# A change to a kernel

A Trainium2 kernel in raw Bass for eight cores. Each change is traced through the code before it is run; then its result is given, and at the end why.

## The inputs

The reference program's inputs, by name, type and shape, before any split over the cores:

~~~text
L0_attn_hidden_states: float32 [4, 2048, 2048]
L0_attn_w_q: float32 [128, 2048]
L0_attn_w_k: float32 [128, 2048]
L0_attn_w_v: float32 [128, 2048]
L0_attn_w_o: float32 [2048, 128]
L0_attn_gate: float32 [1]
L0_attn_M: float32 [128, 128]
L0_attn_z: float32 [128]
L0_ffn_w_gate: float32 [8192, 2048]
L0_ffn_w_up: float32 [8192, 2048]
L0_ffn_w_down: float32 [2048, 8192]
~~~

## The kernel

This version passes the check below. Parts that the changes do not touch are left out, as marked.

~~~python
import numpy as np
import concourse.bass as bass
import concourse.mybir as mybir
from concourse.bass_utils import run_bass_kernel_spmd
from contextlib import ExitStack
F32 = mybir.dt.float32
BF16 = mybir.dt.bfloat16
F16 = mybir.dt.float16
F8 = mybir.dt.float8e4
U16 = mybir.dt.uint16
Alu = mybir.AluOpType
Act = mybir.ActivationFunctionType
Axis = mybir.AxisListType
B, S, H, D, I = 4, 2048, 2048, 128, 8192
T = 1024
HT = T // 2
NC = H // 128
NG = I // 2048
EPS_ATT = 1e-6
EPS_LN = 1e-5
W_UNIT = 2.0 ** -14
A_UNIT = 2.0 ** -6
W_MAX = 6.0 * W_UNIT
A_MAX = 7.5 * A_UNIT
ROUND_512 = 1.5 * 2.0 ** 32
STICKY = 2.0 ** 110
TINY = 2.0 ** -100
SILU_SCALE = 2.0 ** 16
Y_SCALE = 2.0 ** 32
EXP_BITS = 0x7F80
ALL_BITS = 0x7FFF
KV_ORDER = (0, 1, 4, 5, 2, 3, 6, 7)
def units():
    order = [("gu", 0, t) for t in range(NC)]
    for g in range(NG):
        if g + 1 < NG:
            order += [("gu", g + 1, t) for t in range(NC)]
        order += [("dn", g, j) for j in range(NC // 2)]
    return order
UNITS = units()
NU = len(UNITS)
def gu_index(v):
    if 0 <= v < NU and UNITS[v][0] == "gu":
        return UNITS[v][1] * NC + UNITS[v][2]
    return None
def dn_index(v):
    if 0 <= v < NU and UNITS[v][0] == "dn":
        return (UNITS[v][1] * (NC // 2) + UNITS[v][2]) * 4
    return None
def gu_unit(n):
    return [v for v in range(NU) if gu_index(v) == n][0]
def dn_unit(e):
    return [v for v in range(NU) if dn_index(v) == e - e % 4][0]
LAST = (NG - 1) * NC * 2
DN_ALL = NG * NC * 2
def part_buffer(e):
    return (e // 2) % 2
def part_uses(e, b):
    return sum(1 for k in range(0, e - e % 2, 2) if part_buffer(k) == b)
def slots_to_quantize(u):
    if not 0 <= u < NU:
        return []
    kind, g, t = UNITS[u]
    if kind == "gu" and g > 0:
        return [(g - 1) * NC + t]
    if kind == "dn" and g == NG - 2:
        return [(NG - 1) * NC + 2 * t, (NG - 1) * NC + 2 * t + 1]
    return []
def build_program():
    nc = bass.Bass("TRN2", target_bir_lowering=False)
    xown = nc.dram_tensor("xown", [NC, 128, T], F32, kind="ExternalInput").ap()
    xprev = nc.dram_tensor("xprev", [NC, 128, T], F32, kind="ExternalInput").ap()
    wqA = nc.dram_tensor("wqA", [128, H], F32, kind="ExternalInput").ap()
    wkA = nc.dram_tensor("wkA", [128, H], F32, kind="ExternalInput").ap()
    wvA = nc.dram_tensor("wvA", [128, H], F32, kind="ExternalInput").ap()
    woA = nc.dram_tensor("woA", [128, H], F32, kind="ExternalInput").ap()
    Mm = nc.dram_tensor("Mm", [D, D], F32, kind="ExternalInput").ap()
    zv = nc.dram_tensor("zv", [D, 1], F32, kind="ExternalInput").ap()
    gate = nc.dram_tensor("gate", [128, 1], F32, kind="ExternalInput").ap()
    cflag = nc.dram_tensor("cflag", [128, 1], F32, kind="ExternalInput").ap()
    umask = nc.dram_tensor("umask", [128, 128], F32, kind="ExternalInput").ap()
    identf = nc.dram_tensor("identf", [128, 128], F32, kind="ExternalInput").ap()
    swapf = nc.dram_tensor("swapf", [128, 128], F32, kind="ExternalInput").ap()
    onesh = nc.dram_tensor("onesh", [128, 128], F32, kind="ExternalInput").ap()
    wgA = nc.dram_tensor("wgA", [NG, NC, 128, H], F32, kind="ExternalInput").ap()
    wuA = nc.dram_tensor("wuA", [NG, NC, 128, H], F32, kind="ExternalInput").ap()
    wdA = nc.dram_tensor("wdA", [NG, NC, 128, H], F32, kind="ExternalInput").ap()
    yout = nc.dram_tensor("y", [8, 128, H], F32, kind="ExternalOutput").ap()
    resd = nc.dram_tensor("resd", [NC // 2, 128, 8, 2, 128], F32, kind="Internal").ap()
    with ExitStack() as st:
        sem = lambda n: st.enter_context(nc.semaphore(n))
        sb = lambda n, shp, dt=F32: st.enter_context(nc.sbuf_tensor(n, shp, dt))
        XQ = sb("XQ", [128, NC * T], BF16)
        INTER = sb("INTER", [128, NC * T])
        IQ = sb("IQ", [128, NC * T], BF16)
        WST = [sb("WST0", [128, 4096]), sb("WST1", [128, 4096])]
        ABS = sb("ABS", [128, 4096], BF16)
        Y16 = sb("Y16", [128, 4096], F16)
        WQ = [sb("WQ0", [128, 4096], BF16), sb("WQ1", [128, 4096], BF16)]
        YB = sb("YB", [128, 2 * HT])
        IM = sb("IM", [128, 4 * T], BF16)
        IABS, IRUN, IEM, IINV = (IM[:, i * T:(i + 1) * T] for i in range(4))
        Q8 = sb("Q8", [128, T], F8)
        AM = [sb("AM0", [128, 256], BF16), sb("AM1", [128, 256], BF16)]
        AMX = sb("AMX", [128, 256], BF16)
        WEM = sb("WEM", [128, 256], BF16)
        WINV = sb("WINV", [128, 256], BF16)
        swapb = sb("swapb", [128, 128], BF16)
        bank = [st.enter_context(nc.psum_tensor(f"bank{i}", [128, 512], F32)) for i in range(8)]
        psP, psI = bank[6], bank[7]
        kvbank = lambda k: bank[k % 4][:, (k // 4) * 256:(k // 4 + 1) * 256]
        rbank = (bank[3], bank[4], bank[5], bank[7])
        turn_bank = lambda n: (bank[0], bank[3], bank[4], bank[5])[n % 4] if n < NC + 8 else psI
        islot = lambda t: INTER[:, t * T:(t + 1) * T]
        ihalf = lambda t, hf: INTER[:, t * T + hf * HT:t * T + (hf + 1) * HT]
        ps = lambda p: bank[p % 6]
        psG = lambda n, hf: ps(4 * gu_unit(n) + 2 * hf)
        psU = lambda n, hf: ps(4 * gu_unit(n) + 2 * hf + 1)
        psD = lambda e: ps(4 * dn_unit(e) + e % 4)
        hi_of = lambda ap: ap.bitcast(BF16).rearrange("p (n two) -> p n two", two=2)[:, :, 1]
        lo16 = lambda ap: ap.bitcast(U16).rearrange("p (n two) -> p n two", two=2)[:, :, 0]
        lobf = lambda ap: ap.bitcast(BF16).rearrange("p (n two) -> p n two", two=2)[:, :, 0]
        wtile = lambda v, i: WST[v % 2][:, i * 2048:(i + 1) * 2048]
        pair3 = lambda ap: ap.rearrange("p (i c m) -> p i c m", i=2, m=128)
        part = [YB[:], IM[:, 0:2 * T].bitcast(F32)]
        ypair = lambda e: part[part_buffer(e)]
        ypart = lambda e: ypair(e)[:, (e % 2) * HT:(e % 2 + 1) * HT]
        words = lambda a, n: IQ[:, 2 * a:2 * (a + n)].bitcast(F32)
        halfs = lambda a, n: IQ[:, 2 * a:2 * a + n]
        mwords = lambda a, n: IM[:, 2 * a:2 * (a + n)].bitcast(F32)
        mhalfs = lambda a, n: IM[:, 2 * a:2 * a + n]
        wat = [INTER[:, (8 + 2 * i) * T:(10 + 2 * i) * T] for i in range(4)]
        xbf = lambda c: XQ[:, c * T:(c + 1) * T]
        wkv, wqb, wob = IM, halfs(0, 2048), halfs(1024, 2048)
        sqT, skT = words(2048, 1024), words(3072, 1024)
        zeros = halfs(2048, 512)
        skm = [words(4096 + 128 * k, 128) for k in range(8)]
        v1m = [words(5120 + 130 * k, 129) for k in range(8)]
        mzs = [words(6160 + 258 * i, 258) for i in range(2)]
        psk = [words(6676 + 128 * i, 128) for i in range(2)]
        pv1 = [words(6932 + 130 * i, 129) for i in range(2)]
        xsum = words(6676, 1024)
        wsum, wmean = words(7700, 1), words(7701, 1)
        exq = [words(512 * i, 512) for i in range(2)]
        obf = halfs(0, 1024)
        msk = [mwords(128 * i, 128) for i in range(2)]
        mout = mwords(256, 128)
        obt = [mhalfs(384 + 64 * i, 128) for i in range(2)]
        den, rec, rgs = mwords(512, 2), mwords(514, 2), mwords(516, 2)
        mhi = [mhalfs(520 + 256 * i, 512) for i in range(2)]
        mlo = [mhalfs(1032 + 256 * i, 512) for i in range(2)]
        lsq = [words(a, 512) for a in (2048, 3072, 4096, 5120)]
        rstd = [words(2560, 512), words(4608, 512)]
        var = [words(3584, 512), words(5640, 512)]
        umask_s, onesh_s, swapf_s, ident_s = (YB[:, 128 * i:128 * (i + 1)] for i in range(4))
        gate_s, cflag_s, gs = YB[:, 512:513], YB[:, 513:514], YB[:, 514:516]
        identb = YB[:, 516:580].bitcast(BF16)
        negb = YB[:, 580:644].bitcast(BF16)
        pex = [YB[:, 644 + 128 * i:772 + 128 * i] for i in range(2)]
        turned = [words(a, 512) for a in (0, 512, 1024, 1536, 6656, 7168)]
        yt = INTER[:].rearrange("p (j k m) -> p j k m", k=8, m=256)
        sums = YB[:, 512:640]
        ysum = lambda k, s, j: sums[:, k * 16 + s * 8 + j:k * 16 + s * 8 + j + 1]
        junk = [YB[:, 256 * i:256 * (i + 1)] for i in range(2)]
        tot = [YB[:, 640 + 16 * b:644 + 16 * b] for b in range(4)]
        avg = [YB[:, 644 + 16 * b:648 + 16 * b] for b in range(4)]
        fvar = [YB[:, 648 + 16 * b:650 + 16 * b] for b in range(4)]
        fstd = [YB[:, 650 + 16 * b:652 + 16 * b] for b in range(4)]
        off = YB[:, 704:712]
        yres = [words(2048 * k, 2048) for k in range(4)] + [WST[k // 2][:, (k % 2) * 2048:(k % 2 + 1) * 2048] for k in range(4)]
        d_const = sem("d_const")
        d_turn = [sem(f"d_turn{i}") for i in range(6)]
        d_wat = [sem(f"d_wat{i}") for i in range(4)]
        d_x = [sem(f"d_x{c}") for c in range(NC)]
        d_w = [[sem(f"d_w{s}{i}") for i in range(2)] for s in range(2)]
        d_acc = [sem(f"d_acc{i}") for i in range(2)]
        d_rl = [sem(f"d_rl{j}") for j in range(NC // 2)]
        d_out = sem("d_out")
        wat_cast, w_sum, w_mean, cst_bf, neg_set, zero_set, gate_sig, gate_two = (
            sem("wat_cast"), sem("w_sum"), sem("w_mean"), sem("cst_bf"), sem("neg_set"), sem("zero_set"), sem("gate_sig"), sem("gate_two"))
        xp_cast, pkv_chunk, pk_exp, pk_min, pk_sig, pv_cp, s_mm, s_cp = (
            sem("xp_cast"), sem("pkv_chunk"), sem("pk_exp"), sem("pk_min"), sem("pk_sig"), sem("pv_cp"),
            sem("s_mm"), sem("s_cp"))
        v_ones, x_cast, x_add, x_mean, m_hi, m_lo, qk_mm, qk_exp, qk_min, qk_sig = (
            sem("v_ones"), sem("x_cast"), sem("x_add"), sem("x_mean"), sem("m_hi"), sem("m_lo"),
            sem("qk_mm"), sem("qk_exp"), sem("qk_min"), sem("qk_sig"))
        kv_mm, k_exp, k_min, k_sig, v_cp = sem("kv_mm"), sem("k_exp"), sem("k_min"), sem("k_sig"), sem("v_cp")
        a_mm, a_msk, st_mm, st_add, o_mm, o_den, o_rec, o_rg, o_mem, o_out, o_tr, o_cp = (
            sem("a_mm"), sem("a_msk"), sem("st_mm"), sem("st_add"), sem("o_mm"), sem("o_den"), sem("o_rec"),
            sem("o_rg"), sem("o_mem"), sem("o_out"), sem("o_tr"), sem("o_cp"))
        r_mm, r_ev, r_sq, ln_sum, ln_var, ln_rec, ln_std, ln_nrm = (
            sem("r_mm"), sem("r_ev"), sem("r_sq"), sem("ln_sum"), sem("ln_var"), sem("ln_rec"),
            sem("ln_std"), sem("ln_nrm"))
        x_abs, x_run, x_perm, x_max, x_em, x_inv, xq_y, xq_c, xq_o = (
            sem("x_abs"), sem("x_run"), sem("x_perm"), sem("x_max"), sem("x_em"), sem("x_inv"),
            sem("xq_y"), sem("xq_c"), sem("xq_o"))
        w_abs, w_stk, w_l1, w_l2, w_l3, w_am, w_perm, w_max, w_em, w_inv, w_y, w_mag, w_clip, w_q = (
            sem("w_abs"), sem("w_stk"), sem("w_l1"), sem("w_l2"), sem("w_l3"), sem("w_am"), sem("w_perm"),
            sem("w_max"), sem("w_em"), sem("w_inv"), sem("w_y"), sem("w_mag"), sem("w_clip"), sem("w_q"))
        gu_mm, i_silu, i_mul, i_abs, i_run, i_perm, i_max, i_em, i_inv = (
            sem("gu_mm"), sem("i_silu"), sem("i_mul"), sem("i_abs"), sem("i_run"), sem("i_perm"), sem("i_max"),
            sem("i_em"), sem("i_inv"))
        iq_y, iq_c, iq_o = sem("iq_y"), sem("iq_c"), sem("iq_o")
        dn_mm, dn_cp, dn_add = sem("dn_mm"), sem("dn_cp"), sem("dn_add")
        t_mm, t_cp = sem("t_mm"), sem("t_cp")
        y_sq, y_tot, y_avg, y_msq, y_var, y_rec, y_std, y_off, y_nrm_s, y_nrm_v = (
            sem("y_sq"), sem("y_tot"), sem("y_avg"), sem("y_msq"), sem("y_var"), sem("y_rec"), sem("y_std"),
            sem("y_off"), sem("y_nrm_s"), sem("y_nrm_v"))
        def multiplied(h, v):
            if gu_index(v) is not None:
                h.wait_ge(gu_mm, 2 * gu_index(v) + 2)
            else:
                h.wait_ge(dn_mm, dn_index(v) + 4)
        def down_read(h, n):
            h.wait_ge(dn_cp, min(n, LAST))
            if n > LAST:
                h.wait_ge(dn_add, 2 * (n - LAST))
        def bank_read(h, p):
            if p >= 0:
                if gu_index(p // 4) is not None:
                    h.wait_ge(i_mul, 2 * gu_index(p // 4) + (p % 4) // 2 + 1)
                else:
                    down_read(h, dn_index(p // 4) + p % 4 + 1)
        with nc.Block() as blk:
            @blk.sync
            def _(h):
                def load(v, i):
                    kind, g, t = UNITS[v]
                    if kind == "gu":
                        src = (wgA, wuA)[i][g, t]
                    else:
                        src = wdA[g, 2 * t + i]
                    if v >= 2:
                        h.wait_ge(w_y, 2 * (v - 2) + i + 1)
                    h.dma_start(out=wtile(v, i), in_=src).then_inc(d_w[v % 2][i], 16)
                def load_xp(c):
                    if c >= 8:
                        h.wait_ge(wat_cast, (c - 8) // 2 + 1)
                    h.dma_start(out=islot(c), in_=xprev[c]).then_inc(d_x[c], 16)
                h.dma_start(out=wat[0], in_=wkA).then_inc(d_wat[0], 16)
                h.dma_start(out=wat[1], in_=wvA).then_inc(d_wat[1], 16)
                load_xp(0)
                load_xp(1)
                h.dma_start(out=umask_s, in_=umask).then_inc(d_const, 16)
                h.dma_start(out=onesh_s, in_=onesh).then_inc(d_const, 16)
                h.dma_start(out=swapf_s, in_=swapf).then_inc(d_const, 16)
                h.dma_start(out=ident_s, in_=identf).then_inc(d_const, 16)
                h.dma_start(out=gate_s, in_=gate).then_inc(d_const, 16)
                h.dma_start(out=cflag_s, in_=cflag).then_inc(d_const, 16)
                for i in range(2):
                    h.dma_start(out=mzs[i][:, 0:128], in_=Mm).then_inc(d_const, 16)
                    h.dma_start(out=mzs[i][:, 128:129], in_=zv).then_inc(d_const, 16)
# ... lines 253 to 270 left out
                for n in range(2 * NC):
                    h.wait_ge(t_cp, n + 1)
                    c, hf = n % NC, n // NC
                    h.dma_start(out=resd[c // 2][:, 4 * hf:4 * hf + 4, c % 2, :],
                                in_=turned[n % 6].rearrange("p (k m) -> p k m", m=128)).then_inc(d_turn[n % 6], 16)
                for v in range(5, NU):
                    for i in range(2):
                        load(v, i)
                    if UNITS[v - 4][0] == "dn" and UNITS[v - 4][1] == NG - 2:
                        j = UNITS[v - 4][2]
                        e = (NG - 2) * NC * 2 + 4 * j
                        h.wait_ge(iq_y, (NG - 1) * NC + 2 * j + 2)
                        for k in (e, e + 2):
                            h.wait_ge(d_acc[part_buffer(k)], 16 * (part_uses(k, part_buffer(k)) + 1))
                        h.dma_start(out=yt[:, j], in_=resd[j].rearrange("p k i m -> p k (i m)")).then_inc(d_rl[j], 16)
                for n in range(16):
                    k, i = n // 2, n % 2
                    if k % 2 == 0:
                        h.wait_ge(y_nrm_s, k + i + 1)
                    else:
                        h.wait_ge(y_nrm_v, k + i)
                    h.dma_start(out=yout[k][:, i * T:(i + 1) * T], in_=yres[k][:, i * T:(i + 1) * T]).then_inc(d_out, 16)
                h.wait_ge(d_out, 16 * 16)
            @blk.tensor
            def _(h):
                def perm_weights(v):
                    h.wait_ge(w_am, v + 1)
                    if v >= 1:
                        h.wait_ge(w_max, v)
                    h.matmul(psP[:, (v % 2) * 256:(v % 2 + 1) * 256], swapb[:], AM[v % 2][:],
                             start=True, stop=True).then_inc(w_perm, 1)
                def perm_x(hf):
                    h.wait_ge(x_run, (hf + 1) * (NC - 1))
                    if hf > 0:
                        h.wait_ge(x_max, hf)
                    h.matmul(psI[:], swapb[:], IRUN[:, hf * HT:(hf + 1) * HT], start=True, stop=True).then_inc(x_perm, 1)
                def perm_inter(g, hf):
                    h.wait_ge(i_run, (g + 1) * (NC - 1))
                    if hf > 0 or g > 0:
                        h.wait_ge(i_max, 2 * g + hf)
                    h.matmul(psI[:], swapb[:], IRUN[:, hf * HT:(hf + 1) * HT], start=True, stop=True).then_inc(i_perm, 1)
                def turn(n):
                    c, hf = n % NC, n // NC
                    tb = turn_bank(n)
                    h.wait_ge(ln_nrm, n + 1)
                    if n >= NC + 8:
                        h.wait_ge(t_cp, n)
                    elif n >= 4:
                        h.wait_ge(t_cp, n - 3)
                    for q in range(4):
                        mm = h.transpose(tb[:, q * 128:(q + 1) * 128], ihalf(c, hf)[:, q * 128:(q + 1) * 128], ident_s)
                    mm.then_inc(t_mm, 1)
                def clear_kv():
                    for k in range(4):
                        h.matmul(bank[k][:], zeros[:, 0:128], zeros, start=True, stop=False)
# ... lines 326 to 328 left out
                for c in range(NC):
                    h.wait_ge(xp_cast, c + 1)
                    for k in range(8):
                        mm = h.matmul(kvbank(k), xbf(c)[:, k * 128:(k + 1) * 128], wkv[:, c * 256:(c + 1) * 256],
                                      start=False, stop=(c == NC - 1 and k >= 4))
                    mm.then_inc(pkv_chunk, 1)
                    if c == 7:
# ... lines 336 to 346 left out
                for c in range(NC):
# ... lines 348 to 355 left out
                    for k in range(8):
                        mm = h.matmul(kvbank(k), xbf(c)[:, k * 128:(k + 1) * 128], wkv[:, c * 256:(c + 1) * 256],
                                      start=False, stop=(c == NC - 1 and k >= 4))
                mm.then_inc(kv_mm, 1)
                h.wait_ge(qk_sig, 4)
# ... lines 361 to 363 left out
                for k in range(8):
                    sl = slice(k * 128, (k + 1) * 128)
                    h.wait_ge(k_sig, KV_ORDER.index(k) + 1)
                    h.wait_ge(v_cp, KV_ORDER.index(k) + 1)
# ... lines 368 to 431 left out
                for c in range(NC):
                    h.wait_ge(xq_o, c + 1)
                    for n, hf in ((0, 0), (0, 1), (1, 0)):
# ... lines 435 to 438 left out
                        if c == NC - 1:
                            mm.then_inc(gu_mm, 1)
                    if c < 8:
                        turn(NC + 8 + c)
                bank_read(h, 1)
                for c in range(NC):
                    xs = XQ[:, c * T + HT:c * T + 2 * HT]
                    h.matmul(psG(1, 1)[:], WQ[1][:, c * 128:(c + 1) * 128], xs, start=(c == 0), stop=(c == NC - 1))
                    mm = h.matmul(psU(1, 1)[:], WQ[1][:, 2048 + c * 128:2048 + (c + 1) * 128], xs,
                                  start=(c == 0), stop=(c == NC - 1))
                mm.then_inc(gu_mm, 1)
                for v in range(2, NU):
                    kind, g, t = UNITS[v]
                    wq = WQ[v % 2]
                    after_group = kind is not None and v > 0 and UNITS[v - 1][0] == "gu" and UNITS[v - 1][2] == NC - 1
                    h.wait_ge(w_q, v + 1)
                    if kind == "gu":
                        n = gu_index(v)
                        for hf in range(2):
                            bank_read(h, 4 * v + 2 * hf - 5)
                            for c in range(NC):
# ... lines 460 to 464 left out
                                if c == NC - 1:
                                    mm.then_inc(gu_mm, 1)
                                if hf == 1 and c == 1 and after_group:
                                    perm_inter(UNITS[v - 1][1], 0)
                                if hf == 1 and c == 8 and after_group:
                                    perm_inter(UNITS[v - 1][1], 1)
                                if hf == 1 and c == NC - 1 and v + 2 < NU:
                                    perm_weights(v + 2)
                    else:
                        e0 = dn_index(v)
                        src = IQ if g < NG - 1 else XQ
                        w3 = pair3(wq[:])
                        for b in range(4):
# ... lines 478 to 481 left out
                            for q in range(2):
                                k = 2 * b + q
                                dst = psD(e)[:, q * 256:(q + 1) * 256].rearrange("p (i m) -> p i m", i=2)
                                for c in range(NC):
                                    mm = h.matmul(dst, src[:, c * T + k * 128:c * T + (k + 1) * 128], w3[:, :, c, :],
                                                  start=(c == 0), stop=(c == NC - 1))
                                    if b == 2 and after_group and (q, c) == (0, 4):
                                        perm_inter(UNITS[v - 1][1], 0)
                                    if b == 2 and after_group and (q, c) == (1, 8):
                                        perm_inter(UNITS[v - 1][1], 1)
                                if b == 3 and q == 0 and v + 2 < NU:
                                    perm_weights(v + 2)
                            mm.then_inc(dn_mm, 1)
            @blk.scalar
            def _(h):
                def weight_abs(v, i):
                    h.wait_ge(d_w[v % 2][i], 16 * (v // 2 + 1))
                    if v >= 1:
                        h.wait_ge(w_am, v)
                    h.activation(ABS[:, i * 2048:(i + 1) * 2048], hi_of(wtile(v, i)), Act.Abs).then_inc(w_abs, 1)
                def weight_sticky(v, i):
                    h.activation(lobf(wtile(v, i)), lo16(wtile(v, i)), Act.Copy, scale=STICKY).then_inc(w_stk, 1)
                def silu(n, hf):
                    h.wait_ge(gu_mm, 2 * n + hf + 1)
                    if n >= NC:
                        h.wait_ge(iq_y, n - NC + 1)
                    elif n == 0 and hf == 0:
                        h.wait_ge(xq_y, NC)
                    h.activation(ihalf(n % NC, hf), psG(n, hf)[:], Act.Silu, scale=SILU_SCALE).then_inc(i_silu, 1)
                def inter_abs(n):
                    g, t = n // NC, n % NC
                    h.wait_ge(i_mul, 2 * n + 2)
                    if t == 0:
                        if g == 0:
                            h.wait_ge(x_inv, 2)
                        else:
                            h.wait_ge(i_inv, g)
                        if g >= 2:
                            h.wait_ge(d_acc[1], 16 * part_uses((g - 1) * 2 * NC, 1))
                        dst = IRUN
                    else:
                        if n >= 2:
                            h.wait_ge(i_run, g * (NC - 1) + t - 1)
                        if t == 1 and g >= 2:
                            h.wait_ge(d_acc[1], 16 * part_uses((g - 1) * 2 * NC, 1))
                        dst = IABS
                    h.activation(dst[:], hi_of(islot(t)), Act.Abs).then_inc(i_abs, 1)
                def down_copy(e):
                    h.wait_ge(dn_mm, e + 1)
                    b, g = part_buffer(e), e // (2 * NC)
                    if part_uses(e, b) > 0:
                        h.wait_ge(d_acc[b], 16 * part_uses(e, b))
                    if b == 1:
                        h.wait_ge(i_run, (g + 2) * (NC - 1))
                        h.wait_ge(i_inv, g + 2)
                    h.activation(ypart(e), psD(e)[:], Act.Copy, scale=Y_SCALE).then_inc(dn_cp, 1)
                def y_square(e):
                    j, b = (e - LAST) // 4, (e - LAST) % 4
                    if e == LAST:
                        h.wait_ge(d_acc[0], 16 * part_uses(LAST, 0))
                    for k in (2 * b, 2 * b + 1):
                        h.wait_ge(dn_add, 8 * j + k + 1)
                        if 8 * j + k >= 2:
                            h.wait_ge(y_sq, 8 * j + k - 1)
                        h.activation(junk[k % 2], yt[:, j, k, :], Act.Square, accum_out=ysum(k, 1, j)).then_inc(y_sq, 1)
                def turn_copy(n):
                    h.wait_ge(t_mm, n + 1)
                    if n >= 6:
                        h.wait_ge(d_turn[n % 6], 16 * (n // 6))
                    elif n < 4:
                        h.wait_ge(r_mm, 2 * NC)
                    h.activation(turned[n % 6], turn_bank(n)[:], Act.Copy).then_inc(t_cp, 1)
                def cast_xp(c):
                    h.wait_ge(d_x[c], 16)
                    h.activation(xbf(c), islot(c), Act.Copy).then_inc(xp_cast, 1)
                def square(n):
                    h.wait_ge(r_ev, n + 1)
                    if n >= 4:
                        h.wait_ge(ln_sum, n - 3)
                    h.activation(lsq[n % 4], ihalf(n % NC, n // NC), Act.Square).then_inc(r_sq, 1)
                def root(hf):
                    h.wait_ge(ln_rec, hf + 1)
                    h.activation(rstd[hf], var[hf], Act.Sqrt).then_inc(ln_std, 1)
                def norm_abs(hf, c):
                    n = hf * NC + c
                    h.wait_ge(ln_nrm, n + 1)
                    if c == 0:
                        dst = IRUN[:, hf * HT:(hf + 1) * HT]
                    else:
                        if c >= 3:
                            h.wait_ge(x_run, hf * (NC - 1) + c - 2)
                        elif hf > 0:
                            h.wait_ge(x_run, NC - 1)
                        dst = IABS[:, (c % 2) * HT:(c % 2 + 1) * HT]
                    h.activation(dst, hi_of(ihalf(c, hf)), Act.Abs).then_inc(x_abs, 1)
# ... lines 577 to 654 left out
                for v in range(3, NU + 2):
                    w, u = v - 2, v - 1
                    last = dn_index(w) is not None and dn_index(w) >= LAST
                    if gu_index(w) is not None:
                        silu(gu_index(w), 1)
                    elif dn_index(w) is not None and not last:
                        down_copy(dn_index(w) + 2)
                    if v + 1 < NU:
                        weight_abs(v + 1, 0)
                    if gu_index(w) is not None:
                        inter_abs(gu_index(w))
                    elif dn_index(w) is not None and not last:
                        down_copy(dn_index(w) + 3)
                    if v + 1 < NU:
                        weight_abs(v + 1, 1)
                    if gu_index(u) is not None:
                        silu(gu_index(u), 0)
                    elif dn_index(u) is not None and dn_index(u) < LAST:
                        down_copy(dn_index(u))
                    if last and w < NU - 1:
                        y_square(dn_index(w))
                        y_square(dn_index(w) + 1)
                    if v + 1 < NU:
                        weight_sticky(v + 1, 0)
                    if dn_index(u) is not None and dn_index(u) < LAST:
                        down_copy(dn_index(u) + 1)
                    if last and w < NU - 1:
                        y_square(dn_index(w) + 2)
                    if v + 1 < NU:
                        weight_sticky(v + 1, 1)
                    if last and w < NU - 1:
                        y_square(dn_index(w) + 3)
                y_square(DN_ALL - 4)
                for b in range(4):
# ... lines 689 to 692 left out
                    h.wait_ge(y_off, b + 1)
                    h.wait_ge(iq_o, NG * NC)
                    for i in range(2):
                        h.activation(yres[2 * b][:, i * T:(i + 1) * T].rearrange("p (j m) -> p j m", m=256),
# ... lines 697 to 699 left out
            def _(h):
                def tree1(v):
                    a = pair3(ABS[:])
                    h.wait_ge(w_abs, 2 * v + 2)
                    h.tensor_tensor(a[:, :, 0:8], a[:, :, 0:8], a[:, :, 8:16], Alu.max).then_inc(w_l1, 1)
                def tree2(v):
                    a = pair3(ABS[:])
                    h.wait_ge(w_l1, v + 1)
                    h.tensor_tensor(a[:, :, 0:4], a[:, :, 0:4], a[:, :, 4:8], Alu.max).then_inc(w_l2, 1)
                def tree3(v):
                    a = pair3(ABS[:])
                    h.wait_ge(w_l2, v + 1)
                    h.tensor_tensor(a[:, :, 0:2], a[:, :, 0:2], a[:, :, 2:4], Alu.max).then_inc(w_l3, 1)
                def tree4(v):
                    a = pair3(ABS[:])
                    h.wait_ge(w_l3, v + 1)
                    if v >= 2:
                        h.wait_ge(w_max, v - 1)
                        h.wait_ge(w_perm, v - 1)
                    h.tensor_tensor(AM[v % 2][:].rearrange("p (i m) -> p i m", m=128), a[:, :, 0], a[:, :, 1],
                                    Alu.max).then_inc(w_am, 1)
                def weight_max(v):
                    h.wait_ge(w_perm, v + 1)
                    h.scalar_tensor_tensor(AMX[:], AM[v % 2][:], TINY, psP[:, (v % 2) * 256:(v % 2 + 1) * 256],
                                           Alu.max, Alu.max).then_inc(w_max, 1)
                def weight_pow(v):
                    h.wait_ge(w_max, v + 1)
                    if v > 0:
                        h.wait_ge(w_q, v)
                    h.tensor_scalar(WINV[:].bitcast(U16), AMX[:].bitcast(U16), ALL_BITS, EXP_BITS,
                                    Alu.bitwise_xor, Alu.bitwise_and).then_inc(w_inv, 1)
                    h.tensor_single_scalar(WEM[:].bitcast(U16), AMX[:].bitcast(U16), EXP_BITS,
                                           Alu.bitwise_and).then_inc(w_em, 1)
                def weight_div(v, i):
                    h.wait_ge(w_inv, v + 1)
                    h.wait_ge(w_stk, 2 * v + i + 1)
                    inv = WINV[:, i * 128:(i + 1) * 128].unsqueeze(1).broadcast_to([128, NC, 128])
                    h.scalar_tensor_tensor(Y16[:, i * 2048:(i + 1) * 2048].rearrange("p (c m) -> p c m", m=128),
                                           wtile(v, i).rearrange("p (c m) -> p c m", m=128), W_UNIT * 2.0, inv,
                                           Alu.mult, Alu.mult).then_inc(w_y, 1)
                def weight_round(v):
                    h.wait_ge(w_y, 2 * v + 2)
                    h.tensor_scalar(Y16[:].bitcast(U16), Y16[:].bitcast(U16), ROUND_512, -ROUND_512,
                                    Alu.add, Alu.add).then_inc(w_mag, 1)
                def weight_clip(v):
                    h.wait_ge(w_mag, v + 1)
                    h.tensor_scalar(Y16[:], Y16[:], W_MAX, -W_MAX, Alu.min, Alu.max).then_inc(w_clip, 1)
                def weight_mul(v):
                    h.wait_ge(w_clip, v + 1)
                    h.wait_ge(w_em, v + 1)
                    if v >= 2:
                        multiplied(h, v - 2)
                    em = WEM[:].rearrange("p (i m) -> p i m", m=128).unsqueeze(2).broadcast_to([128, 2, NC, 128])
                    h.tensor_tensor(pair3(WQ[v % 2][:]), pair3(Y16[:]), em, Alu.mult).then_inc(w_q, 1)
                def x_scale(hf):
                    sl = slice(hf * HT, (hf + 1) * HT)
                    h.wait_ge(x_perm, hf + 1)
                    h.scalar_tensor_tensor(IRUN[:, sl], IRUN[:, sl], TINY, psI[:], Alu.max, Alu.max).then_inc(x_max, 1)
                    h.wait_ge(x_max, hf + 1)
                    h.tensor_single_scalar(IEM[:, sl].bitcast(U16), IRUN[:, sl].bitcast(U16), EXP_BITS,
                                           Alu.bitwise_and).then_inc(x_em, 1)
                    h.tensor_scalar(IINV[:, sl].bitcast(U16), IRUN[:, sl].bitcast(U16), ALL_BITS, EXP_BITS,
                                    Alu.bitwise_xor, Alu.bitwise_and).then_inc(x_inv, 1)
                def x_div(c):
                    h.wait_ge(x_inv, 2)
                    if c > 0:
                        h.wait_ge(xq_c, c)
                    h.scalar_tensor_tensor(Q8[:], islot(c), A_UNIT * 2.0, IINV[:], Alu.mult, Alu.mult,
                                           saturate=False).then_inc(xq_y, 1)
                def x_clip(c):
                    h.wait_ge(xq_y, c + 1)
                    h.tensor_scalar(xbf(c), Q8[:], A_MAX, -A_MAX, Alu.min, Alu.max).then_inc(xq_c, 1)
                def x_mul(c):
                    h.wait_ge(xq_c, c + 1)
                    h.wait_ge(x_em, 2)
                    h.tensor_tensor(xbf(c), xbf(c), IEM[:], Alu.mult).then_inc(xq_o, 1)
                def inter_scale(g):
                    for hf in range(2):
                        sl = slice(hf * HT, (hf + 1) * HT)
                        h.wait_ge(i_perm, 2 * g + hf + 1)
                        h.scalar_tensor_tensor(IRUN[:, sl], IRUN[:, sl], TINY, psI[:], Alu.max,
                                               Alu.max).then_inc(i_max, 1)
                    h.wait_ge(i_max, 2 * g + 2)
                    if g > 0:
                        h.wait_ge(iq_o, NC * g)
                    else:
                        h.wait_ge(xq_o, NC)
                    h.tensor_single_scalar(IEM[:].bitcast(U16), IRUN[:].bitcast(U16), EXP_BITS,
# ... lines 788 to 790 left out
                def inter_dst(k):
                    return (XQ if k // NC == NG - 1 else IQ)[:, (k % NC) * T:(k % NC + 1) * T]
                def inter_div(k):
                    h.wait_ge(i_inv, k // NC + 1)
                    if k > 0:
                        h.wait_ge(iq_c, k)
                    h.scalar_tensor_tensor(Q8[:], islot(k % NC), A_UNIT * 2.0, IINV[:], Alu.mult, Alu.mult,
                                           saturate=False).then_inc(iq_y, 1)
                def inter_clip(k):
                    g, t = k // NC, k % NC
                    h.wait_ge(iq_y, k + 1)
                    if t == 0 and 1 <= g < NG - 1:
                        h.wait_ge(dn_mm, 2 * NC * g)
                    if t == 0 and g == NG - 1:
                        h.wait_ge(gu_mm, 2 * NC * NG)
                    h.tensor_scalar(inter_dst(k), Q8[:], A_MAX, -A_MAX, Alu.min, Alu.max).then_inc(iq_c, 1)
                def inter_mul(k):
                    h.wait_ge(iq_c, k + 1)
                    h.wait_ge(i_em, k // NC + 1)
                    h.tensor_tensor(inter_dst(k), inter_dst(k), IEM[:], Alu.mult).then_inc(iq_o, 1)
                def mul(n, hf):
                    dst = ihalf(n % NC, hf)
                    h.wait_ge(i_silu, 2 * n + hf + 1)
                    h.tensor_tensor(dst, dst, psU(n, hf)[:], Alu.mult).then_inc(i_mul, 1)
                def run_max(n):
                    g, t = n // NC, n % NC
                    if t == 0:
                        return
                    h.wait_ge(i_abs, n + 1)
                    if t > 1:
                        h.wait_ge(i_run, g * (NC - 1) + t - 1)
                    h.tensor_tensor(IRUN[:], IRUN[:], IABS[:], Alu.max).then_inc(i_run, 1)
                def y_add(e):
                    j, b = (e - LAST) // 4, (e - LAST) % 4
                    h.wait_ge(dn_mm, e + 1)
                    h.wait_ge(d_rl[j], 16)
                    if e == LAST:
                        h.wait_ge(d_acc[0], 16 * part_uses(LAST, 0))
                    for q in range(2):
                        k = 2 * b + q
                        h.scalar_tensor_tensor(yt[:, j, k, :], psD(e)[:, q * 256:(q + 1) * 256], Y_SCALE, yt[:, j, k, :],
                                               Alu.mult, Alu.add, accum_out=ysum(k, 0, j)).then_inc(dn_add, 1)
                def y_statistics(b):
                    h.wait_ge(y_sq, 8 * (NC // 2) - 6 + 2 * b)
                    h.wait_ge(dn_add, 8 * (NC // 2) - 6 + 2 * b)
                    h.tensor_reduce(tot[b], sums[:, 32 * b:32 * (b + 1)].rearrange("p (r j) -> p r j", j=8), Axis.X,
                                    Alu.add).then_inc(y_tot, 1)
                    h.wait_ge(y_tot, b + 1)
                    h.tensor_single_scalar(avg[b], tot[b], 1.0 / H, Alu.mult).then_inc(y_avg, 1)
# ... lines 840 to 842 left out
                    h.wait_ge(y_msq, b + 1)
                    h.scalar_tensor_tensor(fvar[b], square, EPS_LN, tot[b][:, 0:2], Alu.add, Alu.subtract).then_inc(y_var, 1)
                    h.wait_ge(y_var, b + 1)
                    h.reciprocal(fvar[b], fvar[b]).then_inc(y_rec, 1)
                def y_result(b):
                    h.wait_ge(y_std, b + 1)
                    h.scalar_tensor_tensor(off[:, b:b + 1], avg[b][:, 0:1], -1.0, fstd[b][:, 0:1], Alu.mult,
                                           Alu.mult).then_inc(y_off, 1)
                    k = 2 * b + 1
                    for i in range(2):
                        h.tensor_scalar(yres[k][:, i * T:(i + 1) * T].rearrange("p (j m) -> p j m", m=256),
                                        yt[:, 4 * i:4 * i + 4, k, :], avg[b][:, 2:3], fstd[b][:, 1:2], Alu.subtract,
                                        Alu.mult).then_inc(y_nrm_v, 1)
                def quantize(v):
                    weight_max(v)
                    weight_pow(v)
                    weight_div(v, 0)
                    weight_div(v, 1)
                    weight_round(v)
                    weight_clip(v)
                def tree(v):
                    tree1(v)
                    tree2(v)
                    tree3(v)
                    tree4(v)
                def kv_sigma(i):
                    k = KV_ORDER[i]
                    h.wait_ge(k_exp, i + 1)
                    h.tensor_single_scalar(pex[i % 2], pex[i % 2], 1.0, Alu.min).then_inc(k_min, 1)
                    h.wait_ge(k_min, i + 1)
                    h.scalar_tensor_tensor(skm[k], kvbank(k)[:, 0:128], 0.0, pex[i % 2], Alu.max, Alu.add).then_inc(k_sig, 1)
                def scan(k):
                    pa, po = bank[4 + k % 2], bank[6 + k % 2]
# ... lines 876 to 881 left out
                    if k < 7:
# ... lines 883 to 885 left out
                        h.tensor_tensor(mzs[(k + 1) % 2][:, 129:258], mzs[k % 2][:, 129:258], pa[:, 256:385],
                                        Alu.add).then_inc(st_add, 1)
                    h.wait_ge(o_mm, k + 1)
                    h.tensor_single_scalar(den, po[:, 128:258:129], EPS_ATT, Alu.add).then_inc(o_den, 1)
                    h.wait_ge(o_den, k + 1)
                    h.reciprocal(rec, den).then_inc(o_rec, 1)
# ... lines 892 to 898 left out
                    h.scalar_tensor_tensor(obt[k % 2], po[:, 129:257], rgs[:, 1:2], mout, Alu.mult,
                                           Alu.add).then_inc(o_out, 1)
                def mean_low(hf):
                    h.wait_ge(m_hi, hf + 1)
                    h.tensor_tensor(mlo[hf], bank[1 + hf][:], mhi[hf], Alu.subtract).then_inc(m_lo, 1)
                def variance(hf):
                    h.wait_ge(ln_sum, (hf + 1) * NC)
                    h.tensor_single_scalar(var[hf], bank[1 + hf][:], EPS_LN, Alu.add).then_inc(ln_var, 1)
                    h.wait_ge(ln_var, hf + 1)
                    h.reciprocal(var[hf], var[hf]).then_inc(ln_rec, 1)
                def norm_run(hf, c):
                    n, sl = hf * (NC - 1) + c, slice(hf * HT, (hf + 1) * HT)
                    h.wait_ge(x_abs, hf * NC + c + 1)
                    if c > 1:
                        h.wait_ge(x_run, n - 1)
                    h.tensor_tensor(IRUN[:, sl], IRUN[:, sl], IABS[:, (c % 2) * HT:(c % 2 + 1) * HT],
                                    Alu.max).then_inc(x_run, 1)
# ... lines 916 to 929 left out
                h.wait_ge(gate_sig, 1)
                h.tensor_scalar(gs[:, 1:2], gs[:, 0:1], -1.0, 1.0, Alu.mult, Alu.add).then_inc(gate_two, 1)
                tree(0)
                quantize(0)
# ... lines 934 to 936 left out
                h.wait_ge(d_wat[3], 16)
                h.tensor_reduce(wsum, wat[3], Axis.X, Alu.add).then_inc(w_sum, 1)
                h.wait_ge(w_sum, 1)
                h.tensor_single_scalar(wmean, wsum, 1.0 / H, Alu.mult).then_inc(w_mean, 1)
# ... lines 941 to 945 left out
                for k in range(8):
# ... lines 947 to 951 left out
                    h.scalar_tensor_tensor(psk[k % 2], kvbank(k)[:, 0:128], 0.0, pex[k % 2], Alu.max,
                                           Alu.add).then_inc(pk_sig, 1)
                h.wait_ge(s_mm, 8)
                h.tensor_single_scalar(mzs[0][:, 129:258], bank[4][:, 0:129], cflag_s, Alu.mult).then_inc(s_cp, 1)
                for c in range(1, NC):
# ... lines 957 to 959 left out
                    for hf in range(2):
                        acc_x = xsum[:, hf * HT:(hf + 1) * HT]
                        if c > 1:
                            h.wait_ge(x_add, 2 * (c - 2) + hf + 1)
                        h.tensor_tensor(acc_x, ihalf(0, hf) if c == 1 else acc_x, ihalf(c, hf), Alu.add).then_inc(x_add, 1)
                for n in range(4):
                    dst = (sqT, skT)[n % 2][:, (n // 2) * HT:(n // 2 + 1) * HT]
                    h.wait_ge(qk_exp, n + 1)
                    h.tensor_single_scalar(exq[n % 2], exq[n % 2], 1.0, Alu.min).then_inc(qk_min, 1)
                    h.wait_ge(qk_min, n + 1)
                    h.scalar_tensor_tensor(dst, bank[4 + n][:], 0.0, exq[n % 2], Alu.max, Alu.add).then_inc(qk_sig, 1)
                h.wait_ge(gate_two, 1)
                for i in range(4):
# ... lines 973 to 980 left out
                for n in range(2 * NC):
                    dst = ihalf(n % NC, n // NC)
                    h.wait_ge(r_mm, n + 1)
                    h.tensor_tensor(dst, dst, rbank[n % 4][:], Alu.add).then_inc(r_ev, 1)
                tree(2)
                quantize(2)
# ... lines 987 to 1009 left out
                for v in range(3, NU + 2):
                    w, u = v - 2, v - 1
                    slots = slots_to_quantize(u)
                    group_ends = gu_index(w) is not None and gu_index(w) % NC == NC - 1
                    if gu_index(w) is not None:
                        mul(gu_index(w), 1)
                    if group_ends:
# ... lines 1017 to 1024 left out
                            tree2(v + 1)
                        inter_scale(gu_index(w) // NC)
                        if v + 1 < NU:
                            tree3(v + 1)
                        for k in slots[:1]:
                            inter_div(k)
                        if v + 1 < NU:
                            tree4(v + 1)
                        for k in slots[:1]:
                            inter_clip(k)
                        if v < NU:
                            weight_round(v)
                        for k in slots[:1]:
                            inter_mul(k)
                        for k in slots[1:]:
                            inter_div(k)
                        if v < NU:
                            weight_clip(v)
                        for k in slots[1:]:
                            inter_clip(k)
                        if v < NU:
                            weight_mul(v)
                        for k in slots[1:]:
                            inter_mul(k)
                    else:
                        if v < NU:
                            weight_max(v)
                        for k in slots[:1]:
                            inter_div(k)
                        if v < NU:
                            weight_pow(v)
                        for k in slots[:1]:
                            inter_clip(k)
                        if v < NU:
                            weight_div(v, 0)
                        if dn_index(w) is not None and dn_index(w) >= LAST and w < NU - 1:
                            y_add(dn_index(w) + 3)
                        for k in slots[:1]:
                            inter_mul(k)
                        for k in slots[1:]:
                            inter_div(k)
                        if v + 1 < NU:
                            tree1(v + 1)
                        for k in slots[1:]:
                            inter_clip(k)
                        if v < NU:
                            weight_div(v, 1)
                        if v + 1 < NU:
                            tree2(v + 1)
                        if gu_index(w) is not None:
                            run_max(gu_index(w))
                        for k in slots[1:]:
                            inter_mul(k)
                        if v + 1 < NU:
                            tree3(v + 1)
                        if v < NU:
                            weight_round(v)
                        if v + 1 < NU:
                            tree4(v + 1)
                        if v < NU:
                            weight_clip(v)
                            weight_mul(v)
                    if gu_index(u) is not None:
                        mul(gu_index(u), 0)
                    elif dn_index(u) is not None and LAST <= dn_index(u) and u < NU - 1:
                        for e in range(dn_index(u), dn_index(u) + 3):
                            y_add(e)
                y_add(DN_ALL - 4)
                for b in range(4):
                    y_statistics(b)
                    if b < 3:
                        y_add(DN_ALL - 3 + b)
                    y_result(b)
            @blk.gpsimd
            def _(h):
                for i in range(6):
                    h.wait_ge(d_turn[i], 16 * len(range(i, 2 * NC, 6)))
                for e in range(0, LAST, 2):
                    j, b = (e // 4) % (NC // 2), (e // 2) % 2
                    if e >= 2 * NC and j == 0 and b == 0:
                        for i in range(2):
                            h.wait_ge(d_acc[i], 16 * part_uses(e, i))
                    h.wait_ge(dn_cp, e + 2)
                    h.dma_start(out=resd[j][:, 4 * b:4 * b + 4].rearrange("p k i m -> p (k i m)"), in_=ypair(e),
                                accum_op=Alu.add).then_inc(d_acc[b], 16)
    return nc
_NC_CACHE = [None]
def rows_of_h(a):
    a = a.reshape((64, 2, 16) + a.shape[1:])
    return np.moveaxis(a, (2, 1, 0), (0, 1, 2)).reshape((16, 128) + a.shape[3:])
def kernel(L0_attn_hidden_states, L0_attn_w_q, L0_attn_w_k, L0_attn_w_v, L0_attn_w_o,
           L0_attn_gate, L0_attn_M, L0_attn_z, L0_ffn_w_gate, L0_ffn_w_up, L0_ffn_w_down):
    f = lambda a: np.asarray(a, dtype=np.float32)
    x = f(L0_attn_hidden_states).reshape(B * S, H)
    xT = [np.ascontiguousarray(rows_of_h(x[c * T:(c + 1) * T].T)) for c in range(8)]
    proj = lambda w: np.ascontiguousarray(rows_of_h(f(w).T).transpose(1, 0, 2).reshape(128, H))
    wqA, wkA, wvA = proj(L0_attn_w_q), proj(L0_attn_w_k), proj(L0_attn_w_v)
    woA = np.ascontiguousarray(rows_of_h(f(L0_attn_w_o)).transpose(2, 0, 1).reshape(128, H))
    Mm = np.ascontiguousarray(f(L0_attn_M))
    zz = np.ascontiguousarray(f(L0_attn_z).reshape(D, 1))
    gate = np.ascontiguousarray(np.broadcast_to(f(L0_attn_gate).reshape(1, 1), (128, 1)))
    def up_tiles(w):
        w = f(w).reshape(NG, 64, 2, 16, 64, 2, 16)
        return np.ascontiguousarray(w.transpose(0, 3, 5, 4, 6, 2, 1)).reshape(NG, NC, 128, H)
    def down_tiles(w):
        w = f(w).reshape(64, 2, 16, NG, 64, 2, 16)
        return np.ascontiguousarray(w.transpose(3, 2, 5, 4, 6, 1, 0)).reshape(NG, NC, 128, H)
    wgA, wuA, wdA = up_tiles(L0_ffn_w_gate), up_tiles(L0_ffn_w_up), down_tiles(L0_ffn_w_down)
    umask = np.ascontiguousarray(np.triu(np.ones((128, 128), dtype=np.float32)))
    ident = np.eye(128, dtype=np.float32)
    swap = np.ascontiguousarray(np.roll(ident, 64, axis=0))
    onesh = np.full((128, 128), 1.0 / H, dtype=np.float32)
    zeros_x = np.zeros((NC, 128, T), dtype=np.float32)
    cf1 = np.ones((128, 1), dtype=np.float32)
    cf0 = np.zeros((128, 1), dtype=np.float32)
    if _NC_CACHE[0] is None:
        _NC_CACHE[0] = build_program()
    nc = _NC_CACHE[0]
    in_maps = []
    for c in range(8):
        in_maps.append({
            "xown": xT[c], "xprev": xT[c - 1] if c % 2 == 1 else zeros_x,
            "wqA": wqA, "wkA": wkA, "wvA": wvA, "woA": woA, "Mm": Mm, "zv": zz, "gate": gate,
            "cflag": cf1 if c % 2 == 1 else cf0, "umask": umask, "identf": ident, "swapf": swap, "onesh": onesh,
            "wgA": wgA, "wuA": wuA, "wdA": wdA,
        })
    res = run_bass_kernel_spmd(nc, in_maps, core_ids=list(range(8)))
    out = []
    for r in res.results:
        y = np.asarray(r["y"]).reshape(T, 16, 2, 64)
        out.append(y.transpose(0, 3, 2, 1).reshape(T, H))
    return np.concatenate(out, axis=0).reshape(B, S, H)
~~~

## The check

Each version is built for the chip and then run in the instruction-level simulator with its race detector on. The run must end, and the outputs must be finite and agree with the reference within bounds. A version can fail by a data race, a semaphore race, a deadlock, NaN or inf, wrong values, a read of memory that it has not written, or a refusal by the build. The simulator fills memory that was never written with NaN and refuses most reads of bytes that still belong to an earlier tile.

## Change 1, to the kernel above

~~~diff
--- before.py
+++ after.py
@@ -87,6 +87,7 @@
     wdA = nc.dram_tensor("wdA", [NG, NC, 128, H], F32, kind="ExternalInput").ap()
     yout = nc.dram_tensor("y", [8, 128, H], F32, kind="ExternalOutput").ap()
     resd = nc.dram_tensor("resd", [NC // 2, 128, 8, 2, 128], F32, kind="Internal").ap()
+    partd = nc.dram_tensor("partd", [NG - 2, NC // 2, 128, 8, 2, 128], F32, kind="Internal").ap()
     with ExitStack() as st:
         sem = lambda n: st.enter_context(nc.semaphore(n))
         sb = lambda n, shp, dt=F32: st.enter_context(nc.sbuf_tensor(n, shp, dt))
@@ -174,6 +175,7 @@
         d_x = [sem(f"d_x{c}") for c in range(NC)]
         d_w = [[sem(f"d_w{s}{i}") for i in range(2)] for s in range(2)]
         d_acc = [sem(f"d_acc{i}") for i in range(2)]
+        d_def = sem("d_def")
         d_rl = [sem(f"d_rl{j}") for j in range(NC // 2)]
         d_out = sem("d_out")
         wat_cast, w_sum, w_mean, cst_bf, neg_set, zero_set, gate_sig, gate_two = (
@@ -1097,16 +1099,30 @@
                     y_result(b)
             @blk.gpsimd
             def _(h):
-                for i in range(6):
-                    h.wait_ge(d_turn[i], 16 * len(range(i, 2 * NC, 6)))
                 for e in range(0, LAST, 2):
-                    j, b = (e // 4) % (NC // 2), (e // 2) % 2
-                    if e >= 2 * NC and j == 0 and b == 0:
+                    g, j, b = e // (2 * NC), (e // 4) % (NC // 2), (e // 2) % 2
+                    rows = slice(4 * b, 4 * b + 4)
+                    h.wait_ge(dn_cp, e + 2)
+                    if g < NG - 2:
+                        h.dma_start(out=partd[g, j][:, rows].rearrange("p k i m -> p (k i m)"),
+                                    in_=ypair(e)).then_inc(d_acc[b], 16)
+                    else:
+                        h.wait_ge(d_def, 16 * ((NG - 2) * (NC // 2)))
+                        h.dma_start(out=resd[j][:, rows].rearrange("p k i m -> p (k i m)"), in_=ypair(e),
+                                    accum_op=Alu.add).then_inc(d_acc[b], 16)
+                    if g < NG - 2 and e % (2 * NC) == 2 * NC - 2:
+                        if g == 0:
+                            for i in range(6):
+                                h.wait_ge(d_turn[i], 16 * len(range(i, 2 * NC, 6)))
                         for i in range(2):
-                            h.wait_ge(d_acc[i], 16 * part_uses(e, i))
-                    h.wait_ge(dn_cp, e + 2)
-                    h.dma_start(out=resd[j][:, 4 * b:4 * b + 4].rearrange("p k i m -> p (k i m)"), in_=ypair(e),
-                                accum_op=Alu.add).then_inc(d_acc[b], 16)
+                            h.wait_ge(d_acc[i], 16 * (part_uses(e, i) + (1 if part_buffer(e) == i else 0)))
+                        for k in range(NC // 2):
+                            h.wait_ge(gu_mm, 2 * ((g + 2) * NC + 2 * k) + 1)
+                            if g > 0:
+                                h.wait_ge(d_def, 16 * ((g - 1) * (NC // 2) + k + 1))
+                            h.dma_start(out=resd[k].rearrange("p k i m -> p (k i m)"),
+                                        in_=partd[g, k].rearrange("p k i m -> p (k i m)"),
+                                        accum_op=Alu.add, max_dma_last_dim=8192).then_inc(d_def, 16)
     return nc
 _NC_CACHE = [None]
 def rows_of_h(a):
~~~

### Trace

1. Hunks in order.
 - Hunk 1 adds the DRAM tensor `partd`, shape [2, 8, 128, 8, 2, 128] F32 (NG = 4, NC = 16).
 - Hunk 2 adds one semaphore, `d_def`.
 - Hunk 3 rewrites the gpsimd block. The `d_turn` waits move to the end of group 0. Groups 0 and 1 store `ypair(e)` to `partd`. Group 2 accumulates to `resd` after a wait on `d_def`. At the end of groups 0 and 1, eight DRAM-to-DRAM accumulates go from `partd[g, k]` to `resd[k]`, each incrementing `d_def`. The old wait on both `d_acc` at the start of a group is removed.

2. Shapes. LAST = 3*32 = 96, so e runs 0, 2, ..., 94 and g is 0, 1 or 2. For e = 0: j = 0, b = 0. For e = 30: j = 7, b = 1. For e = 62: g = 1, j = 7, b = 1. `partd[g, j][:, rows]` is 128 by 4*2*128 = 1024, and `ypair(e)` is 2*HT = 1024 wide. The deferred copy is 128 by 2048 on both sides. Indices g of 0 and 1 fit `partd`'s first dim of 2. An accumulating DMA belongs on the GpSimd queue, where all of these are issued. `max_dma_last_dim=8192` is a builder argument whose handling no printed line shows. A row is 2048 elements, 8192 bytes, so nothing printed puts it over that value.

3. Is `partd` written before it is read? At e = 30, `part_uses(30, 0)` counts k = 0, 4, ..., 28, which is 8, and `part_buffer(30)` is 1, so the wait is `d_acc[0]` >= 128. `part_uses(30, 1)` counts 2, ..., 26, which is 7; plus one gives 8, so `d_acc[1]` >= 128. At e = 62 both are 256. Can these counts be met by the wrong DMA? `down_copy(e)` waits `d_acc[b]` at `16 * part_uses(e, b)` before refilling the buffer, and the store of e waits `dn_cp` at e + 2. Each `d_acc` therefore has one DMA in flight, and the wait at its end names exactly the stores of the group. Every byte of `partd[g]` is written and landed by then.

4. Removed `d_turn` waits. They ordered sync's writes of `resd` before the accumulates. In the new code the first access to `resd` by gpsimd is the deferred DMA of g = 0, which comes after the six waits with counts `16 * len(range(i, 32, 6))`. Those are full totals (6 DMAs for i = 0 and 1, 5 for the others). The stores to `partd` before them touch no `resd` byte.

5. Deadlock? The g = 0 deferral waits `gu_mm` >= 2*(32 + 2k) + 1: 65 for k = 0, 93 for k = 7. These are the gate and up units of group 2, which follow dn group 0 and precede dn group 1 in `UNITS`. Their progress needs `d_acc` from group 0 only: `inter_abs` at g = 2 asks `16 * part_uses(32, 1)` = 128, already met by plain stores. The next gpsimd need is e = 32, after those units. For g = 1 the waits run from 97 to 125, against a total of 128. `inter_abs` at g = 3 asks 256, met by group 1. Nothing in these units waits on `d_def`, so no cycle appears.

6. Group 2 and the final load. `d_def` is waited at 16*2*8 = 256, the full total of 16 DMAs. All deferred accumulates have landed before the first direct accumulate. Within group 2, (j, b) pairs name disjoint regions of `resd`. Sync loads `resd[j]` into `yt` after `d_acc` at `part_uses + 1` for e = 64 + 4j and the following pair, so it comes after the deferred adds through gpsimd's program order. This part is ordered.

7. Group 1's deferral against group 0's. removed For g = 1, k = 0 it asks 16; for k = 1 it asks 32; for k = 7 it asks 128.
 How many increments can be pending? In the g = 0 loop the condition `if g > 0` is false, so all eight DMAs are issued with only `gu_mm` waits between them. No line before the g = 1 loop waits on `d_def`. The `d_acc` waits at e = 62 name stores to `partd`, issued after these adds on the same queue.

8. Can `d_def` >= 16 be met by something other than the DMA of `resd[0]`? The Trainium skill's DMA page says that each of the 16 engines posts its own +1 and that completion across DMAs is not ordered; with two DMAs in flight on one semaphore, a wait for an intermediate multiple of 16 can pass on early increments of a later DMA. In the g = 0 loop eight can be in flight on one semaphore. While they are in flight, the value 16 can be made of sixteen increments from any of the DMAs k = 0 to 7, so it alone does not establish that `resd[0]`'s add has finished.
 At k = 1 there are nine issued DMAs, including g = 1's own add to `resd[0]`.

9. Does `gu_mm` rescue this? The g = 1, k wait for `gu_mm` >= 97 + 4k puts many units between issue of the g = 0 add and the g = 1 add. Tensor's progress to that count waits on no `d_def` value. Same GpSimd queue alone does not close it: the DMA page says that two DMAs through the same engine are not ordered, and that an accumulating DMA beside another access of the same bytes needs the earlier DMA's semaphore.

10. Neighbours. The rest of the code gives in-flight DMAs their own semaphores (`d_x[c]`, `d_rl[j]`, `d_turn[i]`, `d_w[s][i]`) or waits for a full total (`d_out` at 256). `d_def` alone among the printed new waits mixes a shared semaphore with intermediate counts. Values would probably be right in a timed run, since g = 0's adds have long landed, so wrong numbers are not the first symptom.

11. Weighing. Space, liveness, initialization and the final load close on printed lines. The suspected fault is the `d_def` wait for 16, 32, ..., 128 while several DMAs increment the same semaphore. The forecast is a semaphore race at the first g = 1 deferred wait. Unordered accumulates on `resd[k]` would be the data-race side of the same fault and rank second. A pass remains possible if the detector treats DMAs of one queue as completing in order.

Verdict before the run: it fails with a semaphore race (chance of passing: 27 in 100).

### Result

The version passed the check. It also gave the right result on a Trainium2 chip.

## Why change 1 passed

A near version was refused by the build:

~~~text
AssertionError: dma_start(accum_op=add): each DMA descriptor would accumulate 16384 source elements, over the DGE compute engine's limit of 2048 (NEURON_ISA_TPB_DMA_MAX_CCE_ELEMENT); on TRN2 such a descriptor aborts, hangs or returns wrong sums. Pass max_dma_last_dim=8192 (bytes) or smaller to split the rows.
  line 1157, in kernel: _NC_CACHE[0] = build_program()
  line 1100, in build_program: @blk.gpsimd
  line 1123, in _: h.dma_start(out=resd[k].rearrange("p k i m -> p (k i m)"),
~~~

From that version to this one:

~~~diff
--- before.py
+++ after.py
@@ -1123,5 +1123,5 @@
                             h.dma_start(out=resd[k].rearrange("p k i m -> p (k i m)"),
                                         in_=partd[g, k].rearrange("p k i m -> p (k i m)"),
-                                        accum_op=Alu.add).then_inc(d_def, 16)
+                                        accum_op=Alu.add, max_dma_last_dim=8192).then_inc(d_def, 16)
     return nc
 _NC_CACHE = [None]
~~~

The deferred add is where it could most easily have broken, in its shape. `resd[k]` and `partd[g, k]` are both contiguous DRAM blocks of 128 * 2048 = 262144 elements. Without a limit, the near version's message reports 16384 source elements per descriptor, which is 262144 / 16, so rows of 2048 were evidently not kept apart. The only differing text is `max_dma_last_dim=8192`: 8192 bytes are 2048 F32 elements, exactly the limit in the message and the CCE maximum the Trainium skill's DMA page gives. The message decides this rule. The group 2 adds come from `ypair(e)` in SBUF, 1024 elements per partition, and are under it.

Ordering rests on full totals: the six `d_turn` waits before the first add, 256 on `d_def` before group 2. Between the adds of groups 0 and 1 the wait `16 * ((g - 1) * (NC // 2) + k + 1)` is weaker by itself, but the `d_acc` waits at e = 62 stand there too: full totals of stores issued after the group 0 adds on the same Pool queue. The detector accepted it, likely because those totals already show the group 0 adds landed; no output states its rule. The DMA page says that a partial count with several DMAs in flight on one semaphore does not prove a landing. By the same page each engine's +1 lands only after that engine's earlier writes, and a GpSimd DMA posts on all 16 engines, so the full `d_acc` totals at e = 62 prove that the group 0 adds have landed.

The trace in hindsight. Step 11 went wrong: it turned "a semaphore race at the first g = 1 deferred wait" into the forecast. Steps 7 and 8 read the counts rightly, but the ambiguity needs the group 0 adds still in flight. What was assumed unchecked is that the group 0 adds are still in flight at the g = 1 loop, behind the `d_acc` waits at e = 62. Step 9 had already found the large separation in time, and step 10 that values would probably come out right; both pointed towards right numbers, though neither says what the detector reports.

Step 2 was false in its ground: "A row is 2048 elements, 8192 bytes, so nothing printed puts it over that value." It assumed that a descriptor is one row. Both DRAM sides are contiguous, so rows can merge, and the near version's message shows 16384 elements. The argument is what closes that risk, and the 2048-element CCE limit was never tested in the trace.

The second fault it named, unordered adds on `resd[k]`, is not in the passing version, by the same `d_acc` totals; neither run showed harm.

To carry over. When an accumulating DMA is moved to run between two contiguous DRAM tensors, compute the elements per descriptor after rows may merge and compare with the 2048-element limit. For partial counts on a semaphore shared by several GpSimd DMAs, check first whether a waited full total of a later GpSimd DMA already shows the earlier ones landed.
